# Attention output projection: fp16 high/low pairs replaced by single fp32 operands, with the semaphores that ordered them

A Trainium2 kernel in raw Bass, reviewed for correctness before it was run.

## The reference

~~~python
import numpy as np
import jax
import jax.numpy as jnp
def _softmax(x, axis=-1):
    return jax.nn.softmax(x, axis=axis)
def _gelu(x):
    return jax.nn.gelu(x, approximate=True)
def _silu(x):
    return jax.nn.silu(x)
def _sigmoid(x):
    return jax.nn.sigmoid(x)
def _layernorm(x, axis=-1, eps=1e-05):
    m = jnp.mean(x, axis=axis, keepdims=True)
    v = jnp.var(x, axis=axis, keepdims=True)
    return (x - m) / jnp.sqrt(v + eps)
def _scatter_add(tgt, idx, src, axis=0):
    return tgt.at[idx].add(src)
def _segment_sum(src, seg, n):
    return jax.ops.segment_sum(src, seg, n)
kernel_name = 'mk_lm_tower_d1_tok_ids1024_r4_1a19a5'
def setup_inputs(seed: int=0):
    np.random.seed(seed)
    _w = jnp.asarray
    def _rec_inputs():
        import jax
        import jax.numpy as jnp
        _rk = jax.random.key(seed)
        x = jax.random.randint(jax.random.fold_in(_rk, 1), (32, 128), 0, 28, jnp.int32)
        mask_BS_i1_0 = jnp.where(jnp.ones((32, 128), dtype=bool), 1, 0).astype(jnp.int32)
        return (x, mask_BS_i1_0)
    x, mask_BS_i1_0 = _rec_inputs()
    def _L0_tok_setup():
        import jax, jax.numpy as jnp
        import numpy as np
        WINDOW_SIZE = 3
        LN_EPS = 1e-05
        def _sliding_window_features(base_pca, mask_f):
            B, S, F = base_pca.shape
            h = WINDOW_SIZE // 2
            idx = jnp.arange(S)
            start = jnp.maximum(idx - h, 0)
            end = jnp.minimum(idx + h + 1, S)
            masked = base_pca * mask_f[..., None]
            csum = jnp.pad(jnp.cumsum(masked, axis=1), ((0, 0), (1, 0), (0, 0)))
            wsum = csum[:, end, :] - csum[:, start, :]
            mcs = jnp.pad(jnp.cumsum(mask_f, axis=1), ((0, 0), (1, 0)))
            lengths = jnp.maximum(mcs[:, end] - mcs[:, start], 1.0)
            return wsum / lengths[..., None]
        key = jax.random.key(seed)
        ks = jax.random.split(key, 8)
        B, S, V, E = (8, 1024, 28, 256)
        input_ids = jax.random.randint(ks[0], (B, S), 0, V, dtype=jnp.int64)
        attention_mask = jnp.ones((B, S), dtype=jnp.int32)
        emb = jax.random.normal(ks[1], (V, E), dtype=jnp.float32) * 0.02
        emb = emb.at[0].set(0.0)
        pca_lookup = jax.random.normal(ks[2], (V, 20), dtype=jnp.float32)
        proj_w = jax.random.normal(ks[3], (20, E), dtype=jnp.float32) * 0.2
        proj_b = jnp.zeros((E,), dtype=jnp.float32)
        fus_w = jax.random.normal(ks[4], (2 * E, E), dtype=jnp.float32) * 0.02
        fus_b = jnp.zeros((E,), dtype=jnp.float32)
        ln_g = jnp.ones((E,), dtype=jnp.float32)
        ln_b = jnp.zeros((E,), dtype=jnp.float32)
        return {'input_ids': input_ids, 'attention_mask': attention_mask, 'emb': emb, 'pca_lookup': pca_lookup, 'proj_w': proj_w, 'proj_b': proj_b, 'fus_w': fus_w, 'fus_b': fus_b, 'ln_g': ln_g, 'ln_b': ln_b}
    _L0_tok_all = _L0_tok_setup()
    _L0_tok_in = {k: v for k, v in _L0_tok_all.items() if k in ('emb', 'pca_lookup', 'proj_w', 'proj_b', 'fus_w', 'fus_b', 'ln_g', 'ln_b')}
    del _L0_tok_all
    def _L0_attn_setup():
        import jax, jax.numpy as jnp
        import numpy as np
        B, S, D = (4, 512, 256)
        H, K = (16, 64)
        EPS = 0.001
        key = jax.random.key(seed)
        ks = jax.random.split(key, 11)
        s = 0.02
        return {'x': jax.random.normal(ks[0], (B, S, D), jnp.float32), 'Wq': jax.random.normal(ks[1], (D, H, K), jnp.float32) * s, 'bq': jnp.zeros((H, K), jnp.float32), 'Wk': jax.random.normal(ks[2], (D, H, K), jnp.float32) * s, 'bk': jnp.zeros((H, K), jnp.float32), 'Wv': jax.random.normal(ks[3], (D, H, K), jnp.float32) * s, 'bv': jnp.zeros((H, K), jnp.float32), 'Wo': jax.random.normal(ks[4], (H, K, D), jnp.float32) * s, 'bo': jnp.zeros((D,), jnp.float32), 'gamma': jnp.ones((D,), jnp.float32), 'beta': jnp.zeros((D,), jnp.float32)}
    _L0_attn_all = _L0_attn_setup()
    _L0_attn_in = {k: v for k, v in _L0_attn_all.items() if k in ('Wq', 'bq', 'Wk', 'bk', 'Wv', 'bv', 'Wo', 'bo', 'gamma', 'beta')}
    del _L0_attn_all
    def _L0_ffn_setup():
        import jax, jax.numpy as jnp
        import numpy as np
        N_EXPERTS = 16
        TOPK = 2
        CAPACITY_FACTOR = 1.0
        EPS_GATE = 1e-06
        LN_EPS = 1e-05
        key = jax.random.key(seed)
        ks = jax.random.split(key, 8)
        B, S, D, F, E = (4, 512, 256, 1024, N_EXPERTS)
        Fp = F // E
        s = 0.02
        return {'x': jax.random.normal(ks[0], (B, S, D), dtype=jnp.float32), 'wg': s * jax.random.normal(ks[1], (D, E), dtype=jnp.float32), 'bg': jnp.zeros((E,), dtype=jnp.float32), 'w1': s * jax.random.normal(ks[2], (E, D, Fp), dtype=jnp.float32), 'b1': jnp.zeros((E, Fp), dtype=jnp.float32), 'w2': s * jax.random.normal(ks[3], (E, Fp, D), dtype=jnp.float32), 'b2': jnp.zeros((E, D), dtype=jnp.float32), 'gamma': jnp.ones((D,), dtype=jnp.float32), 'beta': jnp.zeros((D,), dtype=jnp.float32)}
    _L0_ffn_all = _L0_ffn_setup()
    _L0_ffn_in = {k: v for k, v in _L0_ffn_all.items() if k in ('wg', 'bg', 'w1', 'b1', 'w2', 'b2', 'gamma', 'beta')}
    del _L0_ffn_all
    return {'x': x, 'mask_BS_i1_0': mask_BS_i1_0, 'L0_tok_emb': _L0_tok_in['emb'], 'L0_tok_pca_lookup': _L0_tok_in['pca_lookup'], 'L0_tok_proj_w': _L0_tok_in['proj_w'], 'L0_tok_proj_b': _L0_tok_in['proj_b'], 'L0_tok_fus_w': _L0_tok_in['fus_w'], 'L0_tok_fus_b': _L0_tok_in['fus_b'], 'L0_tok_ln_g': _L0_tok_in['ln_g'], 'L0_tok_ln_b': _L0_tok_in['ln_b'], 'L0_attn_Wq': _L0_attn_in['Wq'], 'L0_attn_bq': _L0_attn_in['bq'], 'L0_attn_Wk': _L0_attn_in['Wk'], 'L0_attn_bk': _L0_attn_in['bk'], 'L0_attn_Wv': _L0_attn_in['Wv'], 'L0_attn_bv': _L0_attn_in['bv'], 'L0_attn_Wo': _L0_attn_in['Wo'], 'L0_attn_bo': _L0_attn_in['bo'], 'L0_attn_gamma': _L0_attn_in['gamma'], 'L0_attn_beta': _L0_attn_in['beta'], 'L0_ffn_wg': _L0_ffn_in['wg'], 'L0_ffn_bg': _L0_ffn_in['bg'], 'L0_ffn_w1': _L0_ffn_in['w1'], 'L0_ffn_b1': _L0_ffn_in['b1'], 'L0_ffn_w2': _L0_ffn_in['w2'], 'L0_ffn_b2': _L0_ffn_in['b2'], 'L0_ffn_gamma': _L0_ffn_in['gamma'], 'L0_ffn_beta': _L0_ffn_in['beta']}
def reference(x, mask_BS_i1_0, L0_tok_emb, L0_tok_pca_lookup, L0_tok_proj_w, L0_tok_proj_b, L0_tok_fus_w, L0_tok_fus_b, L0_tok_ln_g, L0_tok_ln_b, L0_attn_Wq, L0_attn_bq, L0_attn_Wk, L0_attn_bk, L0_attn_Wv, L0_attn_bv, L0_attn_Wo, L0_attn_bo, L0_attn_gamma, L0_attn_beta, L0_ffn_wg, L0_ffn_bg, L0_ffn_w1, L0_ffn_b1, L0_ffn_w2, L0_ffn_b2, L0_ffn_gamma, L0_ffn_beta):
    import jax
    import jax.numpy as jnp
    def _L0_tok_ref(input_ids, attention_mask, emb, pca_lookup, proj_w, proj_b, fus_w, fus_b, ln_g, ln_b):
        import jax, jax.numpy as jnp
        import numpy as np
        WINDOW_SIZE = 3
        LN_EPS = 1e-05
        def _sliding_window_features(base_pca, mask_f):
            B, S, F = base_pca.shape
            h = WINDOW_SIZE // 2
            idx = jnp.arange(S)
            start = jnp.maximum(idx - h, 0)
            end = jnp.minimum(idx + h + 1, S)
            masked = base_pca * mask_f[..., None]
            csum = jnp.pad(jnp.cumsum(masked, axis=1), ((0, 0), (1, 0), (0, 0)))
            wsum = csum[:, end, :] - csum[:, start, :]
            mcs = jnp.pad(jnp.cumsum(mask_f, axis=1), ((0, 0), (1, 0)))
            lengths = jnp.maximum(mcs[:, end] - mcs[:, start], 1.0)
            return wsum / lengths[..., None]
        token_embeds = emb[input_ids]
        base_pca = pca_lookup[input_ids]
        pca_feat = _sliding_window_features(base_pca, attention_mask.astype(jnp.float32))
        cont = pca_feat @ proj_w + proj_b
        combined = jnp.concatenate([token_embeds, cont], axis=-1)
        fused = combined @ fus_w + fus_b
        mu = jnp.mean(fused, axis=-1, keepdims=True)
        var = jnp.mean(jnp.square(fused - mu), axis=-1, keepdims=True)
        return (fused - mu) * jax.lax.rsqrt(var + LN_EPS) * ln_g + ln_b
    def _L0_attn_ref(x, Wq, bq, Wk, bk, Wv, bv, Wo, bo, gamma, beta):
        import jax, jax.numpy as jnp
        import numpy as np
        B, S, D = (4, 512, 256)
        H, K = (16, 64)
        EPS = 0.001
        q = jnp.einsum('bsd,dhk->bshk', x, Wq) + bq
        k = jnp.einsum('bsd,dhk->bshk', x, Wk) + bk
        v = jnp.einsum('bsd,dhk->bshk', x, Wv) + bv
        scale = 1.0 / jnp.sqrt(jnp.asarray(K, x.dtype))
        scores = jnp.einsum('bqhk,bshk->bhqs', q, k) * scale
        attn = jax.nn.softmax(scores, axis=-1)
        ctx = jnp.einsum('bhqs,bshk->bqhk', attn, v)
        attn_out = jnp.einsum('bqhk,hkd->bqd', ctx, Wo) + bo
        y = x + attn_out
        mu = jnp.mean(y, axis=-1, keepdims=True)
        var = jnp.mean(jnp.square(y - mu), axis=-1, keepdims=True)
        return (y - mu) * jax.lax.rsqrt(var + EPS) * gamma + beta
    def _L0_ffn_ref(x, wg, bg, w1, b1, w2, b2, gamma, beta):
        import jax, jax.numpy as jnp
        import numpy as np
        N_EXPERTS = 16
        TOPK = 2
        CAPACITY_FACTOR = 1.0
        EPS_GATE = 1e-06
        LN_EPS = 1e-05
        B, S, D = x.shape
        E = wg.shape[1]
        capacity = int(CAPACITY_FACTOR * B)
        scores = jax.nn.softmax(x @ wg + bg, axis=-1)
        _, top_i = jax.lax.top_k(scores, TOPK)
        mask = jax.nn.one_hot(top_i, E, dtype=scores.dtype).sum(-2)
        masked = scores * mask
        denom = masked.sum(0, keepdims=True) + EPS_GATE
        route = masked / denom * capacity
        route_e = jnp.transpose(route, (2, 0, 1))
        max_len = S // 2
        _, seq_ids = jax.lax.top_k(route_e, max_len)
        seq_ids = jnp.sort(seq_ids, axis=-1)
        b_idx = jnp.arange(B)[None, :, None]
        xg = x[b_idx, seq_ids]
        h = jnp.einsum('ebld,edf->eblf', xg, w1) + b1[:, None, None, :]
        h = jax.nn.gelu(h, approximate=False)
        out = jnp.einsum('eblf,efd->ebld', h, w2) + b2[:, None, None, :]
        outs = jnp.zeros_like(x).at[b_idx, seq_ids].add(out)
        z = x + outs
        mu = z.mean(-1, keepdims=True)
        var = ((z - mu) ** 2).mean(-1, keepdims=True)
        return (z - mu) / jnp.sqrt(var + LN_EPS) * gamma + beta
    h = _L0_tok_ref(x, mask_BS_i1_0, L0_tok_emb, L0_tok_pca_lookup, L0_tok_proj_w, L0_tok_proj_b, L0_tok_fus_w, L0_tok_fus_b, L0_tok_ln_g, L0_tok_ln_b)
    h = h + _L0_attn_ref(_layernorm(h, axis=-1), L0_attn_Wq, L0_attn_bq, L0_attn_Wk, L0_attn_bk, L0_attn_Wv, L0_attn_bv, L0_attn_Wo, L0_attn_bo, L0_attn_gamma, L0_attn_beta)
    h = h + _L0_ffn_ref(_layernorm(h, axis=-1), L0_ffn_wg, L0_ffn_bg, L0_ffn_w1, L0_ffn_b1, L0_ffn_w2, L0_ffn_b2, L0_ffn_gamma, L0_ffn_beta)
    return h
_drawn_inputs = setup_inputs
def setup_inputs(seed=0):
    import zlib
    import numpy as np
    out = dict(_drawn_inputs(seed))
    spreads = {'L0_tok_proj_b': (0.0, 0.1),
     'L0_tok_fus_b': (0.0, 0.1),
     'L0_tok_ln_g': (1.0, 0.2),
     'L0_tok_ln_b': (0.0, 0.1),
     'L0_attn_bq': (0.0, 0.8),
     'L0_attn_bk': (0.0, 0.8),
     'L0_attn_bv': (0.0, 0.1),
     'L0_attn_bo': (0.0, 0.1),
     'L0_attn_gamma': (1.0, 0.2),
     'L0_attn_beta': (0.0, 0.1),
     'L0_ffn_bg': (0.0, 0.1),
     'L0_ffn_b1': (0.0, 0.8),
     'L0_ffn_b2': (0.0, 0.1),
     'L0_ffn_gamma': (1.0, 0.2),
     'L0_ffn_beta': (0.0, 0.1)}
    factors = {'L0_attn_Wq': 8.0, 'L0_attn_Wk': 8.0}
    for name, (base, spread) in spreads.items():
        noise = np.random.default_rng([zlib.crc32(name.encode()), seed]).standard_normal(out[name].shape)
        drawn = base * np.exp(spread * noise) if base else spread * noise
        out[name] = jnp.asarray(drawn.astype(out[name].dtype))
    for name, factor in factors.items():
        out[name] = (out[name] * factor).astype(out[name].dtype)
    return out
~~~

## The kernel before

This version passed the check below.

Parts that the change does not touch are left out, as marked.

~~~python
from contextlib import ExitStack
import numpy as np
import concourse.bass as bass
from concourse import mybir
F32 = mybir.dt.float32
F16 = mybir.dt.float16
I32 = mybir.dt.int32
ALU = mybir.AluOpType
ACT = mybir.ActivationFunctionType
AX = mybir.AxisListType
P = 128
B, S, D = 32, 128, 256
V = 28
H, K = 16, 64
E, FP = 16, 64
KC = D // P
HD = H * K // P
NJ = E * FP // P
UD = 64
R2, ONE, SHIFT = 2 * V, 2 * V + 1, 2 * V + 2
GB = 4
NG = B // GB
TAKE = S // 2
T_SCALE = 16.0
G_SCALE = 16.0
Y_SCALE = 16.0
W_SCALE = 64.0
X_SCALE = 64.0
MASK_BIG = 32768.0
INPUTS = {
# ... lines 31 to 53 left out
def build(nc, d, out):
    with ExitStack() as ctx:
        def sb(name, shape, dt=F32, scope=ctx):
            return scope.enter_context(nc.sbuf_tensor("s_" + name, shape, dt))
        def sem(name):
            return ctx.enter_context(nc.semaphore(name))
# ... lines 60 to 62 left out
        ident = sb("ident", [P, P])
        g_b, b_b, be1_b, ga1_b, ga2_b, be2_b = (sb(n, [P, D]) for n in ("g_b", "b_b", "be1_b", "ga1_b", "ga2_b", "be2_b"))
        bg_b = sb("bg_b", [P, E])
        w1s = sb("w1s", [P, 2, KC, E * FP], F16)
        w2s = sb("w2s", [P, 2, NJ, D], F16)
        wgs = sb("wgs", [P, 2, KC, E], F16)
        b1T = sb("b1T", [P, NJ])
        b2s = sb("b2s", [P, D], F16)
        expert_of = sb("expert_of", [P, NJ, P], F16)
        mhalf = sb("mhalf", [P, B])
        eps_y, eps_x, eps_z = (sb(n, [P, 1]) for n in ("eps_y", "eps_x", "eps_z"))
        gp = sb("gp", [P, 2, 4, 2, UD], F16)
        zh, zl = sb("zh", [P, HD, D], F16), sb("zl", [P, HD, D], F16)
        mr = sb("mr", [P, D], F16)
        ub = sb("ub", [P, B, 2, P], F16)
        uf = sb("uf", [P, B, UD])
        ones = sb("ones", [P, UD])
        psum = [ctx.enter_context(nc.psum_tensor(f"ps{n}", [P, 512], F32)) for n in range(8)]
        met = sem("met")
        def both(t):
            return t.rearrange("p a b -> p (a b)")
        one = ctx.enter_context(ExitStack())
        def sb1(name, shape, dt=F32):
            return sb(name, shape, dt, one)
        stage = sb1("stage", [P, 4, 2048])
# ... lines 88 to 113 left out
        vh = sb1("vh", [P, B])
        r2, r12 = sb1("r2", [P, B]), sb1("r12", [P, B])
        in_tok, in_tab, in_row, in_qkv, in_qk_b, in_wo, in_w12, in_lnb, in_bo, in_b2 = (
            sem(n) for n in ("in_tok", "in_tab", "in_row", "in_qkv", "in_qk_b", "in_wo", "in_w12", "in_lnb", "in_bo",
                             "in_b2"))
        zeroed = sem("zeroed")
        ids_ok, hot_ok, masked_ok = sem("ids_ok"), sem("hot_ok"), sem("masked_ok")
        cnt_ready, len_ok, shares_ok = sem("cnt_ready"), sem("len_ok"), sem("shares_ok")
        pp_ready, lhs_ok, tab_ready = sem("pp_ready"), sem("lhs_ok"), sem("tab_ready")
        tab_step, tts_ok = sem("tab_step"), sem("tts_ok")
        m_ok, mt_ready, mt_ok = sem("m_ok"), sem("mt_ready"), sem("mt_ok")
        mhi_ok = sem("mhi_ok")
        qkv_ready, qkv_ok, g_ready, ghi_ok, glo_ok, z_ready, zhi_ok, z_ok = (
            sem(n) for n in ("qkv_ready", "qkv_ok", "g_ready", "ghi_ok", "glo_ok", "z_ready", "zhi_ok", "z_ok"))
        w_hi = sem("w_hi")
        st_a, t_a, hi_a, lo_a, f_a, sq_a = (sem(n) for n in ("st_a", "t_a", "hi_a", "lo_a", "f_a", "sq_a"))
        var_ok, r1_ok = sem("var_ok"), sem("r1_ok")
        f_b, h_b, bn_b, ag_b, mv_b, tok_b = (sem(n) for n in ("f_b", "h_b", "bn_b", "ag_b", "mv_b", "tok_b"))
        v2_ok, r2_ok, r12_ok, u_ok = sem("v2_ok"), sem("r2_ok"), sem("r12_ok"), sem("u_ok")
        st_c, t_c, hi_c, lo_c = (sem(n) for n in ("st_c", "t_c", "hi_c", "lo_c"))
        stage_w = stage[:].rearrange("p a (c n) -> p a c n", c=KC)
        wo_v = stage[:, 3, :].rearrange("p (c n) -> p c n", c=HD)
        w1_v = stage2[:, 0, :].rearrange("p (c n) -> p c n", c=KC)
        w2_v = stage2[:, 1, :].rearrange("p (c n) -> p c n", c=NJ)
        cnt_ps = [psum[0][:, 0:16 * (V + 1)].rearrange("p (b v) -> p b v", b=16),
                  psum[1][:, 0:16 * (V + 1)].rearrange("p (b v) -> p b v", b=16)]
        uf_g = uf[:].rearrange("p (g f) u -> p g f u", f=GB)
        ub_g = ub[:].rearrange("p (g f) a t -> p g f a t", f=GB)
        G_PARTS = [(hf, ab, m) for hf in range(2) for ab in range(2) for m in range(2)]
        Z_BANKS = [(0, 2), (1, 3), (4, 6), (5, 7)]
# ... lines 144 to 146 left out
        with nc.Block() as block:
# ... lines 148 to 173 left out
            def _(pool):
# ... lines 175 to 219 left out
                pool.wait_ge(mv_b, B)
                nc.gpsimd.tensor_scalar(var2[:], vh[:], 1e-5, None, ALU.add).then_inc(v2_ok, 1)
                pool.wait_ge(v2_ok, 1)
                nc.gpsimd.tensor_tensor(r2[:], var2[:], mhalf[:], ALU.pow).then_inc(r2_ok, 1)
# ... lines 224 to 230 left out
            def _(act):
                nc.scalar.preload_act_table(ACT.Exp)
                act.wait_ge(tab_step, 4)
                nc.scalar.activation(both(tts[0:UD]), both(tt[:]), ACT.Copy, scale=T_SCALE).then_inc(tts_ok, 1)
                def hi_part(g, t_sem, out_sem):
                    act.wait_ge(t_sem, g.val(1, 1))
                    nc.scalar.activation(ub_g[:, g.val(), :, 0, :], psum[2 + g.par][:].rearrange("p (f t) -> p f t", f=GB),
                                         ACT.Copy).then_inc(out_sem, 1)
                def squares(b, bank):
                    act.wait_ge(f_a, b.val(1, 1))
# ... lines 241 to 253 left out
                act.wait_ge(in_bo, 16)
                nc.scalar.activation(mr[0:UD, :], mbo[:], ACT.Copy, scale=Y_SCALE).then_inc(mhi_ok, 1)
                act.wait_ge(g_ready, 2)
                for hf, ab, m in G_PARTS:
                    nc.scalar.activation(gp[0:UD, hf, m::2, ab, :], g_part(hf, ab, m), ACT.Copy,
                                         scale=G_SCALE * K ** -0.5).then_inc(ghi_ok, 1)
                with act.Fori(0, NG // 2) as k:
                    for g in range(2):
# ... lines 262 to 264 left out
            def _(dve):
# ... lines 266 to 279 left out
                for c in range(KC):
                    nc.vector.tensor_copy(lhs_t[:, KC + c, 0:V], proj_bT[:, c:c + 1].to_broadcast([P, V])).then_inc(lhs_ok, 1)
                    nc.vector.tensor_copy(lhs_t[:, KC + c, V:2 * V], psum[7][:, c * V:(c + 1) * V]).then_inc(lhs_ok, 1)
                dve.wait_ge(cnt_ready, 1)
                for n in range(2):
                    nc.vector.tensor_scalar(cnt_len[:, 16 * n:16 * n + 16].rearrange("p (b o) -> p b o", o=1),
                                            cnt_ps[n][:, :, V:V + 1], 1.0, None, ALU.max).then_inc(len_ok, 1)
                dve.wait_ge(len_ok, 2)
                nc.vector.reciprocal(share[:], cnt_len[:]).then_inc(len_ok, 1)
# ... lines 289 to 297 left out
                dve.wait_ge(tab_step, 1)
                nc.vector.tensor_scalar(msum[0:2 * V, 1:2], msum[0:2 * V, 0:1], -1.0 / D, None, ALU.mult).then_inc(tab_step, 1)
                dve.wait_ge(tab_step, 2)
                nc.vector.tensor_scalar(tt[0:2 * V, 0, :], tab, msum[0:2 * V, 1:2], None, ALU.add).then_inc(tab_step, 1)
                dve.wait_ge(tab_step, 3)
                dve.wait_ge(in_row, 48)
                nc.vector.tensor_tensor(tt[0:2 * V, 1, :], tt[0:2 * V, 0, :], g_b[0:2 * V, :], ALU.mult).then_inc(tab_step, 1)
                dve.wait_ge(tts_ok, 1)
                nc.vector.scalar_tensor_tensor(out=both(tts[UD:P]), in0=both(tt[:]), scalar=T_SCALE, in1=both(tts[0:UD]),
                                               op0=ALU.mult, op1=ALU.subtract).then_inc(tts_ok, 1)
                dve.wait_ge(in_lnb, 16)
                nc.vector.tensor_copy(mb[0:2 * V, :], tt[0:2 * V, 1, :]).then_inc(tab_step, 1)
                dve.wait_ge(tab_step, 5)
                nc.vector.reduce_sum(msum[:, 2:3], mb[:], AX.X).then_inc(tab_step, 1)
                dve.wait_ge(tab_step, 6)
                nc.vector.tensor_scalar(msum[:, 3:4], msum[:, 2:3], -1.0 / D, None, ALU.mult).then_inc(tab_step, 1)
                dve.wait_ge(tab_step, 7)
                nc.vector.tensor_scalar(mbo[:], mb[:], msum[:, 3:4], None, ALU.add).then_inc(m_ok, 1)
                def lo_part(g, hi_sem, out_sem):
                    dve.wait_ge(hi_sem, g.val(1, 1))
                    nc.vector.tensor_tensor(ub_g[:, g.val(), :, 1, :],
                                            psum[2 + g.par][:].rearrange("p (f t) -> p f t", f=GB),
                                            ub_g[:, g.val(), :, 0, :], ALU.subtract).then_inc(out_sem, 1)
                with dve.Fori(0, NG // 2) as k:
                    for g in range(2):
                        lo_part(At(k, g), hi_a, lo_a)
                dve.wait_ge(mt_ready, 1)
                nc.vector.tensor_copy(both(mt[:]), psum[7][:, 0:KC * UD]).then_inc(mt_ok, 1)
                dve.wait_ge(mhi_ok, 1)
                nc.vector.scalar_tensor_tensor(out=mr[UD:P, :], in0=mbo[:], scalar=Y_SCALE, in1=mr[0:UD, :],
                                               op0=ALU.mult, op1=ALU.subtract).then_inc(mhi_ok, 1)
                dve.wait_ge(in_qk_b, 48)
                for n in range(3):
                    dve.wait_ge(qkv_ready, n + 1)
                    src = psum[4 + n][:].rearrange("p (c u) -> p c u", c=HD)
                    nc.vector.tensor_copy(qkv_t[:, n], src).then_inc(qkv_ok, 1)
                    dve.wait_ge(qkv_ok, 2 * n + 1)
                    nc.vector.tensor_copy(qkv_t[:, n, :, ONE:ONE + 1], bT[:, n, :].rearrange("p (c o) -> p c o", o=1))\
                        .then_inc(qkv_ok, 1)
                dve.wait_ge(ghi_ok, len(G_PARTS))
                for hf, ab, m in G_PARTS:
                    nc.vector.scalar_tensor_tensor(out=gp[UD:P, hf, m::2, ab, :], in0=g_part(hf, ab, m),
                                                   scalar=G_SCALE * K ** -0.5, in1=gp[0:UD, hf, m::2, ab, :],
                                                   op0=ALU.mult, op1=ALU.subtract).then_inc(glo_ok, 1)
                for n in range(4):
                    dve.wait_ge(z_ready, n + 1)
                    zc = slice(Z_BANKS[n][0], Z_BANKS[n][1] + 1, 2)
                    zp = psum[4 + n % 3][:].rearrange("p (a n) -> p a n", a=2)
                    nc.vector.tensor_scalar(zh[:, zc, :], zp, Y_SCALE, None, ALU.mult).then_inc(zhi_ok, 1)
                    dve.wait_ge(zhi_ok, n + 1)
                    nc.vector.scalar_tensor_tensor(out=zl[:, zc, :], in0=zp, scalar=Y_SCALE, in1=zh[:, zc, :],
                                                   op0=ALU.mult, op1=ALU.subtract).then_inc(z_ok, 1)
                dve.wait_ge(in_w12, 48)
                dve.wait_ge(in_b2, 16 * 8)
                dve.wait_ge(zeroed, 8)
                parts = ((both(w1s[:, 0]), both(w1s[:, 1]), stage2[:, 0, :]), (both(w2s[:, 0]), both(w2s[:, 1]), stage2[:, 1, :]),
                         (both(wgs[:, 0]), both(wgs[:, 1]), both(wg_f[:])))
                for n, (hi, lo, src) in enumerate(parts):
                    nc.vector.tensor_scalar(hi, src, W_SCALE, None, ALU.mult).then_inc(w_hi, 1)
                for r in (32, 64):
                    nc.vector.tensor_scalar(b2s[r:r + E, :], b2_f[r:r + E, :], W_SCALE, None, ALU.mult).then_inc(w_hi, 1)
                for n, (hi, lo, src) in enumerate(parts):
                    dve.wait_ge(w_hi, n + 1)
                    nc.vector.scalar_tensor_tensor(out=lo, in0=src, scalar=W_SCALE, in1=hi, op0=ALU.mult,
                                                   op1=ALU.subtract).then_inc(w_hi, 1)
                dve.wait_ge(w_hi, 5)
                nc.vector.scalar_tensor_tensor(out=b2s[64:64 + E, :], in0=b2_f[64:64 + E, :], scalar=W_SCALE,
                                               in1=b2s[64:64 + E, :], op0=ALU.mult, op1=ALU.subtract).then_inc(w_hi, 1)
                dve.wait_ge(r1_ok, 1)
                def h_of(b):
# ... lines 368 to 400 left out
            def _(pe):
# ... lines 402 to 413 left out
                for c in range(2 * KC):
                    nc.tensor.matmul(psum[6][0:UD, 0:D], lhs_t[:, c, :], fus_w[:, c, :], start=(c == 0), stop=False)
                nc.tensor.matmul(psum[6][0:UD, 0:D], row1[:], fus_b[:], start=False, stop=True).then_inc(tab_ready, 1)
                def transposes(g, staged, hi_sem, lo_sem, done):
                    pe.wait_ge(staged, g.val(2, 2))
# ... lines 419 to 455 left out
                for n in range(3):
                    for c in range(HD):
                        for kc in range(KC):
                            mm = nc.tensor.matmul(psum[4 + n][:, c * UD:(c + 1) * UD], stage_w[:, n, kc, c * P:(c + 1) * P],
                                                  mt[:, kc, :], start=(kc == 0), stop=(kc == KC - 1))
                    mm.then_inc(qkv_ready, 1)
                pe.wait_ge(qkv_ok, 6)
                for h in range(H):
                    k0 = K * (h % 2)
                    mm = nc.tensor.matmul(psum[h % 2][0:UD, (h // 2) * UD:(h // 2 + 1) * UD], qkv_t[k0:k0 + K, 0, h // 2, :],
                                          qkv_t[k0:k0 + K, 1, h // 2, :], start=True, stop=True)
                    if h >= H - 2:
                        mm.then_inc(g_ready, 1)
                pe.wait_ge(in_wo, 16)
                for n, chunks in enumerate(Z_BANKS):
                    if n >= 3:
                        pe.wait_ge(z_ok, n - 2)
                    for m, p in enumerate(chunks):
                        for ab in range(2):
                            h = 8 * (p // 4) + 4 * ab + p % 4
                            k0 = K * (h % 2)
                            mm = nc.tensor.matmul(psum[4 + n % 3][ab * UD:(ab + 1) * UD, m * D:(m + 1) * D],
                                                  qkv_t[k0:k0 + K, 2, h // 2, :], wo_v[k0:k0 + K, h // 2, :],
                                                  start=True, stop=True)
                    mm.then_inc(z_ready, 1)
                pe.wait_ge(z_ok, 4)
                for b in range(GB):
                    table_rows(At(0, b), 4 + b, 1, f_b)
# ... lines 484 to 494 left out
        xt_all = sb("xt_all", [P, B, 2, KC, P], F16)
        two = ctx.enter_context(ExitStack())
        def sb2(name, shape, dt=F32):
            return sb(name, shape, dt, two)
        uh, ul = sb2("uh", [P, B, UD], F16), sb2("ul", [P, B, UD], F16)
        qh, ql = sb2("qh", [P, 2, 2, 4, P], F16), sb2("ql", [P, 2, 2, 4, P], F16)
        pf = sb2("pf", [P, 4, 512])
        ph, pl = sb2("ph", [P, 2, H, P], F16), sb2("pl", [P, 2, H, P], F16)
        mx = sb2("mx", [P, 2, H])
        mrow = sb2("mrow", [H, 2, P], F16)
        rsum = sb2("rsum", [P, 2, 8])
        cn = sb2("cn", [P, 2, 4, P])
        cth, ctl = sb2("cth", [P, 2, HD, P], F16), sb2("ctl", [P, 2, HD, P], F16)
        bsy, mvy = sb2("bsy", [P, 2, 6]), sb2("mvy", [P, 2, 2])
        vy, ry = sb2("vy", [P, 2]), sb2("ry", [P, 2])
        ytmp = sb2("ytmp", [P, 2, D])
        bsx = sb2("bsx", [P, 2, 6])
        vx, rx, negm = sb2("vx", [P, 2]), sb2("rx", [P, 2]), sb2("negm", [P, 2])
        xc = sb2("xc", [P, 2, D])
        A, ST, CB, MISC, YB = psum[0:2], psum[2:4], psum[4:6], psum[6], psum[7]
        shift_in = [sem(f"shift_in{n}") for n in range(2)]
        uh_ok, ul_ok = sem("uh_ok"), sem("ul_ok")
        q_ready, sm_ready, st_ready, mt2_ready, pv_ready, t_ready, y_ready, xt_ready, lg_ready = (
            sem(n) for n in ("q_ready", "sm_ready", "st_ready", "mt2_ready", "pv_ready", "t_ready", "y_ready", "xt_ready",
                             "lg_ready"))
        qhi_done, exp_done, phi_done, chi_done, mrow_done, xhi_done = (
            sem(n) for n in ("qhi_done", "exp_done", "phi_done", "chi_done", "mrow_done", "xhi_done"))
        qlo_done, max_done, rs_done, cn_done, clo_done, bsy_done, ystat, y_read, h2_done, bsx_done, xstat, xlo_done, lg_done = (
            sem(n) for n in ("qlo_done", "max_done", "rs_done", "cn_done", "clo_done", "bsy_done", "ystat", "y_read", "h2_done",
                             "bsx_done", "xstat", "xlo_done", "lg_done"))
        plo_done, vy_done, ry_done, vx_done, rx_done, neg_done, x_done = (
            sem(n) for n in ("plo_done", "vy_done", "ry_done", "vx_done", "rx_done", "neg_done", "x_done"))
        def flat(t):
            return t.rearrange("p t q -> p (t q)")
        def has(b):
            return 0 <= b < B
        STEPS = range(-2, B + 3)
        with nc.Block() as block:
            @block.sync
            def _(sp):
                def shift_rows(b):
# ... lines 536 to 543 left out
            def _(pool):
                nc.gpsimd.tensor_copy(uh[:], uf[:]).then_inc(uh_ok, 1)
                pool.wait_ge(uh_ok, 1)
                nc.gpsimd.tensor_tensor(ul[:], uf[:], uh[:], ALU.subtract).then_inc(ul_ok, 1)
                def probs_lo(b, j):
                    pool.wait_ge(phi_done, 4 * b + j + 1)
                    if b >= 2:
                        pool.wait_ge(pv_ready, 2 * (b - 2) + j // 2 + 1)
                    nc.gpsimd.tensor_tensor(flat(pl[:, b % 2, 4 * j:4 * j + 4, :]), pf[:, j, :],
                                            flat(ph[:, b % 2, 4 * j:4 * j + 4, :]), ALU.subtract).then_inc(plo_done, 1)
                def root_y(b):
                    p = b % 2
                    pool.wait_ge(ystat, b + 1)
                    nc.gpsimd.tensor_tensor(vy[:, p:p + 1], mvy[:, p, 1:2], eps_y[:], ALU.add).then_inc(vy_done, 1)
                    pool.wait_ge(vy_done, b + 1)
                    nc.gpsimd.tensor_tensor(ry[:, p:p + 1], vy[:, p:p + 1], mhalf[:, 0:1], ALU.pow).then_inc(ry_done, 1)
                def x_rows(b):
                    p = b % 2
                    pool.wait_ge(xstat, b + 1)
                    nc.gpsimd.tensor_tensor(vx[:, p:p + 1], mvx[:, b, 1:2], eps_x[:], ALU.add).then_inc(vx_done, 1)
                    nc.gpsimd.tensor_scalar(negm[:, p:p + 1], mvx[:, b, 0:1], -1.0, 0.0, ALU.mult, ALU.add).then_inc(neg_done, 1)
# ... lines 565 to 584 left out
            def _(act):
                nc.scalar.preload_act_table(ACT.Exp)
                def q_hi(b, hf):
                    act.wait_ge(q_ready, 2 * b + hf + 1)
                    if b >= 2:
                        act.wait_ge(st_ready, 2 * (b - 2) + hf + 1)
                    nc.scalar.activation(flat(qh[:, b % 2, hf]), A[hf][:], ACT.Copy, scale=1.0 / G_SCALE).then_inc(qhi_done, 1)
                def exps(b, j):
                    act.wait_ge(st_ready, 2 * b + j // 2 + 1)
                    if b >= 1:
                        act.wait_ge(plo_done, 4 * (b - 1) + j + 1)
                    nc.scalar.activation(pf[:, j, :], ST[j % 2][:], ACT.Exp).then_inc(exp_done, 1)
                def probs_hi(b, j):
                    act.wait_ge(exp_done, 4 * b + j + 1)
                    if b >= 2:
                        act.wait_ge(pv_ready, 2 * (b - 2) + j // 2 + 1)
                    nc.scalar.activation(flat(ph[:, b % 2, 4 * j:4 * j + 4, :]), pf[:, j, :], ACT.Copy).then_inc(phi_done, 1)
                def context_hi(b, hf):
                    act.wait_ge(t_ready, 2 * b + hf + 1)
                    if b >= 2:
                        act.wait_ge(y_ready, b - 1)
                    nc.scalar.activation(flat(cth[:, b % 2, 4 * hf:4 * hf + 4, :]), CB[hf][:], ACT.Copy).then_inc(chi_done, 1)
                def max_row(b):
                    act.wait_ge(mt2_ready, b + 1)
                    if b >= 2:
                        act.wait_ge(shift_in[b % 2], 32 * (b // 2))
                    nc.scalar.activation(mrow[:, b % 2, :], MISC[0:H, 0:P], ACT.Copy, scale=-1.0).then_inc(mrow_done, 1)
                def x_hi(b):
                    act.wait_ge(xt_ready, b + 1)
                    nc.scalar.activation(xt_all[:, b, 0].rearrange("p c t -> p (c t)"), MISC[:, 0:D], ACT.Copy)\
                        .then_inc(xhi_done, 1)
                for i in STEPS:
                    if has(i + 1):
                        q_hi(i + 1, 1)
# ... lines 619 to 638 left out
            def _(dve):
                def q_lo(b, hf):
# ... lines 641 to 643 left out
                    nc.vector.scalar_tensor_tensor(out=flat(ql[:, b % 2, hf]), in0=A[hf][:], scalar=1.0 / G_SCALE,
                                                   in1=flat(qh[:, b % 2, hf]), op0=ALU.mult, op1=ALU.subtract)\
                        .then_inc(qlo_done, 1)
                def maxima(b, hf):
                    for ab in range(2):
# ... lines 649 to 652 left out
                        nc.vector.tensor_reduce(mx[:, b % 2, c:c + 4], A[ab][:].rearrange("p (h k) -> p h k", h=4), AX.X,
                                                ALU.max).then_inc(max_done, 1)
                def context(b, hf):
                    dve.wait_ge(pv_ready, 2 * b + hf + 1)
                    c = CB[hf][:].rearrange("p (h u) -> p h u", u=UD)
                    r = rsum[:, hf].rearrange("p (h o) -> p h o", o=1)
                    nc.vector.reciprocal(r, c[:, :, ONE:ONE + 1]).then_inc(rs_done, 1)
                    dve.wait_ge(rs_done, 2 * b + hf + 1)
                    if b >= 1:
                        dve.wait_ge(t_ready, 2 * (b - 1) + hf + 1)
                    nc.vector.tensor_tensor(cn[:, hf].rearrange("p t (a u) -> p (t a) u", u=UD), c,
                                            r.to_broadcast([P, 8, UD]), ALU.mult).then_inc(cn_done, 1)
                def context_lo(b, hf):
                    dve.wait_ge(chi_done, 2 * b + hf + 1)
                    if b >= 2:
                        dve.wait_ge(y_ready, b - 1)
                    nc.vector.tensor_tensor(flat(ctl[:, b % 2, 4 * hf:4 * hf + 4, :]), CB[hf][:],
                                            flat(cth[:, b % 2, 4 * hf:4 * hf + 4, :]), ALU.subtract).then_inc(clo_done, 1)
                def output_stats(b):
                    dve.wait_ge(y_ready, b + 1)
                    nc.vector.bn_stats(bsy[:, b % 2, :], YB[:, 0:D]).then_inc(bsy_done, 1)
                    dve.wait_ge(bsy_done, b + 1)
                    if b >= 2:
                        dve.wait_ge(h2_done, b - 1)
                    nc.vector.bn_aggr(mvy[:, b % 2, :], bsy[:, b % 2, :]).then_inc(ystat, 1)
                def y_scaled(b):
                    dve.wait_ge(ystat, b + 1)
                    nc.vector.scalar_tensor_tensor(out=ytmp[:, b % 2, :], in0=YB[:, 0:D], scalar=mvy[:, b % 2, 0:1],
                                                   in1=ga1_b[:], op0=ALU.subtract, op1=ALU.mult).then_inc(y_read, 1)
                def h2(b):
                    dve.wait_ge(y_read, b + 1)
                    dve.wait_ge(ry_done, b + 1)
                    nc.vector.scalar_tensor_tensor(out=tok[:, b, :], in0=ytmp[:, b % 2, :], scalar=ry[:, b % 2:b % 2 + 1],
                                                   in1=tok[:, b, :], op0=ALU.mult, op1=ALU.add).then_inc(h2_done, 1)
                def x_stats(b):
                    dve.wait_ge(h2_done, b + 1)
                    nc.vector.bn_stats(bsx[:, b % 2, :], tok[:, b, :]).then_inc(bsx_done, 1)
                    dve.wait_ge(bsx_done, b + 1)
                    nc.vector.bn_aggr(mvx[:, b, :], bsx[:, b % 2, :]).then_inc(xstat, 1)
                def x_lo(b):
                    dve.wait_ge(xhi_done, b + 1)
                    nc.vector.tensor_tensor(xt_all[:, b, 1].rearrange("p c t -> p (c t)"), MISC[:, 0:D],
                                            xt_all[:, b, 0].rearrange("p c t -> p (c t)"), ALU.subtract).then_inc(xlo_done, 1)
                def logits_out(b):
                    dve.wait_ge(lg_ready, b + 1)
                    nc.vector.tensor_scalar(lg[:, b, :], YB[:, D:D + E], 1.0 / W_SCALE, None, ALU.mult).then_inc(lg_done, 1)
                for i in STEPS:
                    if has(i + 1):
# ... lines 701 to 708 left out
                        context(i - 1, 0)
                    if has(i - 2):
                        h2(i - 2)
                    if has(i - 1):
                        context(i - 1, 1)
                    if has(i - 2):
                        x_stats(i - 2)
                    if has(i + 1):
                        maxima(i + 1, 1)
                    if has(i - 3):
                        x_lo(i - 3)
                        logits_out(i - 3)
                    if has(i - 1):
                        context_lo(i - 1, 0)
                        context_lo(i - 1, 1)
                    if has(i + 2):
                        q_lo(i + 2, 0)
            @block.tensor
            def _(pe):
                def q_rows(b, hf):
                    if b >= 1:
                        pe.wait_ge(max_done, 4 * (b - 1) + 3 + hf)
                    for t in range(4):
                        for part in range(2):
                            mm = nc.tensor.matmul(A[hf][:, t * P:(t + 1) * P], gp[:, hf, t].rearrange("p a u -> p (a u)"),
                                                  ub[:, b, part, :], start=(part == 0), stop=(part == 1))
                    mm.then_inc(q_ready, 1)
                def score_rows(b, hf):
                    if hf == 0:
                        pe.wait_ge(qlo_done, 2 * b + 2)
                    else:
                        pe.wait_ge(max_done, 4 * b + 2)
                    for t in range(4):
                        for ab in range(2):
# ... lines 743 to 750 left out
                        pe.wait_ge(exp_done, 4 * b + 2 * hf)
                    for n, (part, q) in enumerate(((0, qh), (0, ql), (1, qh))):
                        for ab in range(2):
                            r = slice(ab * UD, ab * UD + UD)
                            mm = nc.tensor.matmul(ST[ab][:], ub[r, b, part, :], flat(q[r, b % 2, hf]),
                                                  start=(n == 0), stop=(n == 2))
                    mm.then_inc(st_ready, 1)
                def values(b, hf):
                    if b == 0 and hf == 0:
                        pe.wait_ge(ul_ok, 1)
                    pe.wait_ge(plo_done, 4 * b + 2 * hf + 2)
                    if b >= 1:
                        pe.wait_ge(clo_done, 2 * (b - 1) + hf + 1)
                    for t in range(4):
                        for ab in range(2):
                            c = (2 * t + ab) * UD
                            h = 8 * hf + 4 * ab + t
                            for n, (p, u) in enumerate(((ph, uh), (ph, ul), (pl, uh))):
                                mm = nc.tensor.matmul(CB[hf][:, c:c + UD], p[:, b % 2, h, :], u[:, b, :],
                                                      start=(n == 0), stop=(n == 2))
                    mm.then_inc(pv_ready, 1)
                def turn(b, hf):
                    pe.wait_ge(cn_done, 2 * b + hf + 1)
                    for t in range(4):
                        tp = nc.tensor.transpose(CB[hf][:, t * P:(t + 1) * P], cn[:, hf, t, :], ident[:])
                    tp.then_inc(t_ready, 1)
                def output(b, hf):
                    pe.wait_ge(clo_done, 2 * b + hf + 1)
                    for p in range(4 * hf, 4 * hf + 4):
                        for c, zz in ((cth, zh), (cth, zl), (ctl, zh)):
                            nc.tensor.matmul(YB[:, 0:D], c[:, b % 2, p, :], zz[:, p, :], start=(p == 0 and c is cth and zz is zh),
                                             stop=False)
                def residual(b):
                    for part in range(2):
                        mm = nc.tensor.matmul(YB[:, 0:D], ub[:, b, part, :], mr[:], start=False, stop=(part == 1))
                    mm.then_inc(y_ready, 1)
                def x_cols(b):
                    pe.wait_ge(x_done, b + 1)
                    pe.wait_ge(mrow_done, min(b + 4, B))
                    if b >= 1:
                        pe.wait_ge(xlo_done, b)
                    for c in range(KC):
                        tp = nc.tensor.transpose(MISC[:, c * P:(c + 1) * P], xc[:, b % 2, c * P:(c + 1) * P], ident[:])
                    tp.then_inc(xt_ready, 1)
                def logits(b):
                    pe.wait_ge(xlo_done, b + 1)
                    pe.wait_ge(y_read, min(b + 2, B))
                    if b >= 1:
                        pe.wait_ge(lg_done, b)
                    n = 0
                    for c in range(KC):
# ... lines 802 to 806 left out
                def maxima_cols(b):
                    pe.wait_ge(max_done, 4 * b + 4)
                    if b >= 1:
                        pe.wait_ge(mrow_done, b)
                    if b >= 4:
                        pe.wait_ge(xlo_done, b - 3)
                    nc.tensor.transpose(MISC[0:H, 0:P], mx[:, b % 2, :], ident[:]).then_inc(mt2_ready, 1)
                for i in STEPS:
                    if has(i + 1):
# ... lines 816 to 827 left out
                    if has(i - 3):
                        logits(i - 3)
                    if has(i - 1):
                        turn(i - 1, 0)
                        turn(i - 1, 1)
                    if has(i + 1):
                        maxima_cols(i + 1)
                    if has(i + 2):
                        q_rows(i + 2, 0)
                    if has(i - 1):
                        if i >= 2:
                            pe.wait_ge(y_read, i - 1)
                        if i >= 4:
                            pe.wait_ge(lg_done, i - 3)
                        output(i - 1, 0)
                    if has(i + 2):
                        q_rows(i + 2, 1)
                    if has(i - 1):
                        output(i - 1, 1)
                        residual(i - 1)
        two.close()
        b2_rows = (32, 64)
        takes = sb("takes", [P, B, S], F16)
        three = ctx.enter_context(ExitStack())
        def sb3(name, shape, dt=F32):
            return sb(name, shape, dt, three)
# ... lines 854 to 857 left out
        NT = B * E // P
# ... lines 859 to 869 left out
        with nc.Block() as block:
# ... lines 871 to 894 left out
            def _(dve):
# ... lines 896 to 925 left out
                dve.wait_ge(rt_ready, 1)
                nc.vector.tensor_copy(both(rt[:]), psum[0][:]).then_inc(rt_ok, 1)
                for r in range(TAKE // 8):
                    for n in range(NT):
# ... lines 930 to 937 left out
                dve.wait_ge(repl_ok, NT * TAKE // 8)
                nc.vector.tensor_scalar(both(chosen[:]), both(rt[:]), -1.0, None, ALU.is_equal).then_inc(chosen_ok, 1)
                nc.vector.tensor_scalar(both(unchosen[:]), both(rt[:]), 0.0, -MASK_BIG, ALU.is_ge, ALU.mult)\
                    .then_inc(chosen_ok, 1)
# ... lines 942 to 950 left out
        NH = 4
# ... lines 952 to 963 left out
        HB, ZB = psum[0:NH], psum[4:6]
# ... lines 965 to 979 left out
        with nc.Block() as block:
# ... lines 981 to 1008 left out
            def _(pool):
                pool.wait_ge(vcol_ok, 1)
                nc.gpsimd.tensor_scalar(vx_all[:], vcol[:], 1e-5, None, ALU.add).then_inc(vxa_ok, 1)
                pool.wait_ge(vxa_ok, 1)
                nc.gpsimd.tensor_tensor(rx_all[:], vx_all[:], mhalf[:], ALU.pow).then_inc(rxa_ok, 1)
# ... lines 1014 to 1029 left out
            def _(act):
                nc.scalar.preload_act_table(ACT.Gelu)
                def step(g, now, res):
                    if not now:
                        return
                    for j in range(NJ):
# ... lines 1036 to 1040 left out
                        if g.from_(2) and j == 0:
                            act.wait_ge(z_ready4, g.val(GB, -GB))
                        nc.scalar.activation(hid[:, g.par, 0, j, :], bank[:], ACT.Copy).then_inc(ghi_done, 1)
                groups(act, step)
            @block.vector
# ... lines 1046 to 1128 left out
def kernel(x, mask_BS_i1_0, L0_tok_emb, L0_tok_pca_lookup, L0_tok_proj_w, L0_tok_proj_b, L0_tok_fus_w, L0_tok_fus_b,
# ... lines 1130 to 1160 left out
    arrays["iota"] = np.tile(np.arange(V, dtype=np.float32), (P, 1))
    arrays["countdown"] = np.tile(np.arange(E, 0, -1, dtype=np.float32), (P, 1))
# ... lines 1163 to 1169 left out
    for name, (shape, dt) in INPUTS.items():
        arrays["in_" + name] = arrays.pop(name)
        aps[name] = nc.dram_tensor("in_" + name, shape, dt, kind="ExternalInput").ap()
    out = nc.dram_tensor("out", [B, S, D], F32, kind="ExternalOutput").ap()
# ... lines 1174 to 1177 left out
~~~

## The change

The projection of the attention context by the folded value/output matrix `z` used three fp16 matmuls per head pair, over `cth`/`ctl` and `zh`/`zl`. The change keeps both operands in fp32 (`ctx_t`, `z`) and issues one matmul per head pair. That removes the vector-engine residual passes `context_lo` and the second `z` pass, along with the semaphores `clo_done` and `zhi_ok`. The tensor engine now waits on the scalar engine's `chi_done`, and the wait on `lg_done` before `YB` is reused is raised by one batch.

~~~diff
--- before.py
+++ after.py
@@ -71,9 +71,9 @@
         expert_of = sb("expert_of", [P, NJ, P], F16)
         mhalf = sb("mhalf", [P, B])
         eps_y, eps_x, eps_z = (sb(n, [P, 1]) for n in ("eps_y", "eps_x", "eps_z"))
         gp = sb("gp", [P, 2, 4, 2, UD], F16)
-        zh, zl = sb("zh", [P, HD, D], F16), sb("zl", [P, HD, D], F16)
+        z = sb("z", [P, HD, D])
         mr = sb("mr", [P, D], F16)
         ub = sb("ub", [P, B, 2, P], F16)
         uf = sb("uf", [P, B, UD])
         ones = sb("ones", [P, UD])
@@ -122,10 +122,10 @@
         pp_ready, lhs_ok, tab_ready = sem("pp_ready"), sem("lhs_ok"), sem("tab_ready")
         tab_step, tts_ok = sem("tab_step"), sem("tts_ok")
         m_ok, mt_ready, mt_ok = sem("m_ok"), sem("mt_ready"), sem("mt_ok")
         mhi_ok = sem("mhi_ok")
-        qkv_ready, qkv_ok, g_ready, ghi_ok, glo_ok, z_ready, zhi_ok, z_ok = (
-            sem(n) for n in ("qkv_ready", "qkv_ok", "g_ready", "ghi_ok", "glo_ok", "z_ready", "zhi_ok", "z_ok"))
+        qkv_ready, qkv_ok, g_ready, ghi_ok, glo_ok, z_ready, z_ok = (
+            sem(n) for n in ("qkv_ready", "qkv_ok", "g_ready", "ghi_ok", "glo_ok", "z_ready", "z_ok"))
         w_hi = sem("w_hi")
         st_a, t_a, hi_a, lo_a, f_a, sq_a = (sem(n) for n in ("st_a", "t_a", "hi_a", "lo_a", "f_a", "sq_a"))
         var_ok, r1_ok = sem("var_ok"), sem("r1_ok")
         f_b, h_b, bn_b, ag_b, mv_b, tok_b = (sem(n) for n in ("f_b", "h_b", "bn_b", "ag_b", "mv_b", "tok_b"))
@@ -340,14 +340,11 @@
                                                    scalar=G_SCALE * K ** -0.5, in1=gp[0:UD, hf, m::2, ab, :],
                                                    op0=ALU.mult, op1=ALU.subtract).then_inc(glo_ok, 1)
                 for n in range(4):
                     dve.wait_ge(z_ready, n + 1)
-                    zc = slice(Z_BANKS[n][0], Z_BANKS[n][1] + 1, 2)
-                    zp = psum[4 + n % 3][:].rearrange("p (a n) -> p a n", a=2)
-                    nc.vector.tensor_scalar(zh[:, zc, :], zp, Y_SCALE, None, ALU.mult).then_inc(zhi_ok, 1)
-                    dve.wait_ge(zhi_ok, n + 1)
-                    nc.vector.scalar_tensor_tensor(out=zl[:, zc, :], in0=zp, scalar=Y_SCALE, in1=zh[:, zc, :],
-                                                   op0=ALU.mult, op1=ALU.subtract).then_inc(z_ok, 1)
+                    nc.vector.tensor_scalar(z[:, Z_BANKS[n][0]:Z_BANKS[n][1] + 1:2, :],
+                                            psum[4 + n % 3][:].rearrange("p (a n) -> p a n", a=2),
+                                            Y_SCALE, None, ALU.mult).then_inc(z_ok, 1)
                 dve.wait_ge(in_w12, 48)
                 dve.wait_ge(in_b2, 16 * 8)
                 dve.wait_ge(zeroed, 8)
                 parts = ((both(w1s[:, 0]), both(w1s[:, 1]), stage2[:, 0, :]), (both(w2s[:, 0]), both(w2s[:, 1]), stage2[:, 1, :]),
@@ -503,9 +500,9 @@
         mx = sb2("mx", [P, 2, H])
         mrow = sb2("mrow", [H, 2, P], F16)
         rsum = sb2("rsum", [P, 2, 8])
         cn = sb2("cn", [P, 2, 4, P])
-        cth, ctl = sb2("cth", [P, 2, HD, P], F16), sb2("ctl", [P, 2, HD, P], F16)
+        ctx_t = sb2("ctx_t", [P, 2, HD, P])
         bsy, mvy = sb2("bsy", [P, 2, 6]), sb2("mvy", [P, 2, 2])
         vy, ry = sb2("vy", [P, 2]), sb2("ry", [P, 2])
         ytmp = sb2("ytmp", [P, 2, D])
         bsx = sb2("bsx", [P, 2, 6])
@@ -518,10 +515,10 @@
             sem(n) for n in ("q_ready", "sm_ready", "st_ready", "mt2_ready", "pv_ready", "t_ready", "y_ready", "xt_ready",
                              "lg_ready"))
         qhi_done, exp_done, phi_done, chi_done, mrow_done, xhi_done = (
             sem(n) for n in ("qhi_done", "exp_done", "phi_done", "chi_done", "mrow_done", "xhi_done"))
-        qlo_done, max_done, rs_done, cn_done, clo_done, bsy_done, ystat, y_read, h2_done, bsx_done, xstat, xlo_done, lg_done = (
-            sem(n) for n in ("qlo_done", "max_done", "rs_done", "cn_done", "clo_done", "bsy_done", "ystat", "y_read", "h2_done",
+        qlo_done, max_done, rs_done, cn_done, bsy_done, ystat, y_read, h2_done, bsx_done, xstat, xlo_done, lg_done = (
+            sem(n) for n in ("qlo_done", "max_done", "rs_done", "cn_done", "bsy_done", "ystat", "y_read", "h2_done",
                              "bsx_done", "xstat", "xlo_done", "lg_done"))
         plo_done, vy_done, ry_done, vx_done, rx_done, neg_done, x_done = (
             sem(n) for n in ("plo_done", "vy_done", "ry_done", "vx_done", "rx_done", "neg_done", "x_done"))
         def flat(t):
@@ -602,9 +599,9 @@
                 def context_hi(b, hf):
                     act.wait_ge(t_ready, 2 * b + hf + 1)
                     if b >= 2:
                         act.wait_ge(y_ready, b - 1)
-                    nc.scalar.activation(flat(cth[:, b % 2, 4 * hf:4 * hf + 4, :]), CB[hf][:], ACT.Copy).then_inc(chi_done, 1)
+                    nc.scalar.activation(flat(ctx_t[:, b % 2, 4 * hf:4 * hf + 4, :]), CB[hf][:], ACT.Copy).then_inc(chi_done, 1)
                 def max_row(b):
                     act.wait_ge(mt2_ready, b + 1)
                     if b >= 2:
                         act.wait_ge(shift_in[b % 2], 32 * (b // 2))
@@ -661,14 +658,8 @@
                     if b >= 1:
                         dve.wait_ge(t_ready, 2 * (b - 1) + hf + 1)
                     nc.vector.tensor_tensor(cn[:, hf].rearrange("p t (a u) -> p (t a) u", u=UD), c,
                                             r.to_broadcast([P, 8, UD]), ALU.mult).then_inc(cn_done, 1)
-                def context_lo(b, hf):
-                    dve.wait_ge(chi_done, 2 * b + hf + 1)
-                    if b >= 2:
-                        dve.wait_ge(y_ready, b - 1)
-                    nc.vector.tensor_tensor(flat(ctl[:, b % 2, 4 * hf:4 * hf + 4, :]), CB[hf][:],
-                                            flat(cth[:, b % 2, 4 * hf:4 * hf + 4, :]), ALU.subtract).then_inc(clo_done, 1)
                 def output_stats(b):
                     dve.wait_ge(y_ready, b + 1)
                     nc.vector.bn_stats(bsy[:, b % 2, :], YB[:, 0:D]).then_inc(bsy_done, 1)
                     dve.wait_ge(bsy_done, b + 1)
@@ -717,11 +708,8 @@
                         maxima(i + 1, 1)
                     if has(i - 3):
                         x_lo(i - 3)
                         logits_out(i - 3)
-                    if has(i - 1):
-                        context_lo(i - 1, 0)
-                        context_lo(i - 1, 1)
                     if has(i + 2):
                         q_lo(i + 2, 0)
             @block.tensor
             def _(pe):
@@ -759,9 +747,9 @@
                     if b == 0 and hf == 0:
                         pe.wait_ge(ul_ok, 1)
                     pe.wait_ge(plo_done, 4 * b + 2 * hf + 2)
                     if b >= 1:
-                        pe.wait_ge(clo_done, 2 * (b - 1) + hf + 1)
+                        pe.wait_ge(chi_done, 2 * (b - 1) + hf + 1)
                     for t in range(4):
                         for ab in range(2):
                             c = (2 * t + ab) * UD
                             h = 8 * hf + 4 * ab + t
@@ -774,13 +762,11 @@
                     for t in range(4):
                         tp = nc.tensor.transpose(CB[hf][:, t * P:(t + 1) * P], cn[:, hf, t, :], ident[:])
                     tp.then_inc(t_ready, 1)
                 def output(b, hf):
-                    pe.wait_ge(clo_done, 2 * b + hf + 1)
+                    pe.wait_ge(chi_done, 2 * b + hf + 1)
                     for p in range(4 * hf, 4 * hf + 4):
-                        for c, zz in ((cth, zh), (cth, zl), (ctl, zh)):
-                            nc.tensor.matmul(YB[:, 0:D], c[:, b % 2, p, :], zz[:, p, :], start=(p == 0 and c is cth and zz is zh),
-                                             stop=False)
+                        nc.tensor.matmul(YB[:, 0:D], ctx_t[:, b % 2, p, :], z[:, p, :], start=(p == 0), stop=False)
                 def residual(b):
                     for part in range(2):
                         mm = nc.tensor.matmul(YB[:, 0:D], ub[:, b, part, :], mr[:], start=False, stop=(part == 1))
                     mm.then_inc(y_ready, 1)
@@ -836,10 +822,10 @@
                         q_rows(i + 2, 0)
                     if has(i - 1):
                         if i >= 2:
                             pe.wait_ge(y_read, i - 1)
-                        if i >= 4:
-                            pe.wait_ge(lg_done, i - 3)
+                        if i >= 3:
+                            pe.wait_ge(lg_done, min(i - 2, B))
                         output(i - 1, 0)
                     if has(i + 2):
                         q_rows(i + 2, 1)
                     if has(i - 1):
~~~

## The check

The check is the build for the chip, then a run in the instruction-level simulator with its race detector on. The run must end, and the outputs must be finite and agree with the reference within bounds. The ways it can end:

A. it passes
B. a data race: two accesses to the same memory (SBUF, PSUM or DRAM) that nothing orders, a PSUM bank conflict among them
C. a semaphore race: a wait that different increments can meet, or an increment or clear that is not ordered with a wait and can change what the wait sees
D. deadlock or hang: instructions wait on each other for ever, whether the build finds the cycle, the simulator stops, or the run times out
E. NaN or inf turns up in an output or on the way
F. wrong values: finite, but they differ from the reference by more than the check allows
G. a read of memory that was never written or still holds another tile's data, or an access out of bounds
H. the build refuses the kernel: no space, an operand or instruction that the hardware rules do not allow, or a check of the builder such as low-precision accumulation
I. the chip stops the program with an error

## The review, before the run

The main risk is that `clo_done` carried more order than its name says. `context_lo` came late in the vector engine's step, so PE's wait on it also covered everything the vector engine had issued earlier. Each such access now needs a wait that still covers it.

**`YB`, the least trusted place.** In step i PE runs `logits(i-3)` into `YB[:, D:D+E]`, then `output(i-1, 0)` into `YB[:, 0:D]` of the same bank.
- The vector engine reads the logits in `logits_out(i-3)`. The old wait `lg_done, i - 3` covers only batches up to i-4. The read of i-3 was covered because `context_lo(i-1, 0)` followed `logits_out(i-3)`.
- `chi_done` comes from the scalar engine and does not cover it. The new `pe.wait_ge(lg_done, min(i - 2, B))` does: i=3 waits for 1, which is batch 0, and i=32 waits for 30, which is batch 29. Before i=3 no logits exist.
- The `bn_stats` and `y_scaled` reads of `YB` are covered by `y_read, i - 1`, since `y_scaled` waits on `ystat`.
- `logits(b)` still waits on `y_read` and `lg_done, b`.

**Deadlock.** The raised wait was already implied by the old `clo_done` wait, and `chi_done` precedes what `clo_done` required. `logits_out(i-3)` needs `lg_ready` and `xhi_done`, both fed by PE work placed before `output`. `maxima(i+1, 1)` must also finish before `maxima_cols(i+1)`, which precedes `output`. No new edge closes a cycle.

**`CB` banks.** The chain is `values`, `context` (vector engine), `turn`, `context_hi` (scalar engine), next `values`.
- `values(b, hf)` waits `chi_done >= 2(b-1)+hf+1`, exactly the count after `context_hi(b-1, hf)`.
- `context_hi` waits `t_ready`, which follows `cn_done`, so the vector engine's read is finished too.
- With `context_lo` gone, nothing reads `CB` after `chi_done`.

**`ctx_t`.** It has two slots by `b % 2`. The write for b waits `y_ready, b - 1`, so `residual(b-2)`, and with it PE's reads of that slot, are done. PE reads half `hf` after `chi_done >= 2b+hf+1`. There are 64 increments from one in-order engine, with no second source.

**Other vector-engine reuse.**
- `rsum` and `cn`: `pv_ready(b, hf)` still implies `cn_done(b-1, hf)`, by way of `chi_done`, `t_ready` and `turn`.
- `MISC`: `maxima_cols(i+1)` waits `xlo_done >= i-2`, which includes batch i-3. `x_cols` waits `xlo_done` and `mrow_done`.
- `A`: guarded by `max_done` and `qlo_done`, unchanged.
- `mvy` and `ytmp`: guarded by `h2_done`.

**`z` in the first block.** One `tensor_scalar` per n increments `z_ok`, four in total. n=3 reuses bank 4 after `z_ok >= 1`, and PE then waits for 4. The slices 0:3:2, 1:4:2, 4:7:2 and 5:8:2 cover all eight chunks. The second block starts after the first has ended.

**Space and names.** `z` takes 8×256×4 = 8192 bytes per partition, as the two fp16 halves did. `ctx_t` takes 2×8×128×4 = 8192, also equal. The semaphore tuples match, 7 to 7 and 12 to 12. A second tensor named "z" in the omitted last phase would be a concern, but nothing shown creates one.

**Matmul legality.** Both operands are fp32, stationary 128 columns and moving 256. The kernel already runs fp32 with 128 stationary columns (qkv) and with 256 moving columns (`fus_w`). The group starts once, at `p == 0`, and the fp16 residual matmuls finish it. PSUM accumulates in fp32 whatever the operand dtype (the Trainium skill, "TensorE: Matmul & The Clock Gate"), so mixing the two in one group is sound.

**Numerics.** `Y_SCALE` stays in `z` and in `mr`, so the scale of `YB` is unchanged. The old form dropped the low×low product; fp32 operands should be at least as accurate. A flipped top-2 expert choice is conceivable but improbable.

Chances: A 0.89, B 0.03, C 0.01, D 0.01, E 0.005, F 0.025, G 0.005, H 0.02, I 0.005.

Forecast: A.

## The result

The version passed the check. It also gave the right result on a Trainium2 chip.

## An earlier try

An earlier version of this change failed with a data race:

~~~text
PsumBankConflict: PSUM bank conflict (core 0): PE WRITE(ps7) and the earlier DVE READ(ps7) both use PSUM bank 7, partitions 0-31, and nothing orders them: the earlier instruction is DVE instruction #256 and engine PE is only synchronized with DVE instructions through #255. Two engines may not access one 2048-byte PSUM bank within the same 32-partition quadrant at the same time, reads included and whether or not their bytes overlap (here partitions 0-127 on DVE and 0-127 on PE): the bank is one single-ported RAM per partition and the hardware does not arbitrate. On trn2 the NEFF runs to completion and NRT reports TRAINIUM_NC_ERROR_TYPE_PSUM_COLLISION (NRT_EXEC_COMPLETED_WITH_ERR, code 1004), a colliding read can return corrupted data and a colliding Activation or DVE write is mostly dropped; measured for every pairing of a PE write, an Activation read or write and a DVE read or write in one block, clean across quadrants and across banks. Order the two with a semaphore wait, or put them on different banks. (neuron-cc's scheduler fences such pairs, in a pass concourse does not run; Tile serializes the accesses to each PSUM bank.)
[cut]
~~~

From that version to this one:

~~~diff
--- before.py
+++ after.py
@@ -817,20 +817,20 @@
                         turn(i - 1, 0)
                         turn(i - 1, 1)
                     if has(i + 1):
                         maxima_cols(i + 1)
                     if has(i + 2):
                         q_rows(i + 2, 0)
                     if has(i - 1):
                         if i >= 2:
                             pe.wait_ge(y_read, i - 1)
-                        if i >= 4:
-                            pe.wait_ge(lg_done, i - 3)
+                        if i >= 3:
+                            pe.wait_ge(lg_done, min(i - 2, B))
                         output(i - 1, 0)
                     if has(i + 2):
                         q_rows(i + 2, 1)
                     if has(i - 1):
                         output(i - 1, 1)
                         residual(i - 1)
         two.close()
         b2_rows = (32, 64)
         takes = sb("takes", [P, B, S], F16)
~~~

## Why

**The `YB` bank decided it.** Bank 7 holds two things: the output sum in `YB[:, 0:D]` and the gate logits in `YB[:, D:D+E]`. In step i the tensor engine runs `logits(i-3)` and later `output(i-1, 0)`. The vector engine reads the logits in `logits_out(i-3)`. The columns differ but the bank is the same, so that read must finish before `output` writes.

In the old code the wait that did this was `pe.wait_ge(clo_done, 2 * b + hf + 1)`. The vector engine issued `context_lo(i-1, 0)` after `logits_out(i-3)`, so the count also covered the logits read. The explicit `lg_done, i - 3` reached only batch i-4 and was never enough alone. After the change `output` waits on `chi_done`, which comes from the scalar engine and says nothing about `logits_out(i-3)`.

The earlier try kept `if i >= 4:` and `lg_done, i - 3`. The race detector stopped it with a PE write and a vector-engine read on bank 7, synchronized "through #255" with the culprit at "#256". That fits the code: `logits(b)` waits `xlo_done, b + 1`, and `x_lo(i-3)` is called directly before `logits_out(i-3)`. The instruction numbers were not counted out to a trip. The only difference in the passing version is `pe.wait_ge(lg_done, min(i - 2, B))` under `if i >= 3:`.

**The count.** `logits_out` increments `lg_done` once per batch, so batch i-3 is finished at i-2. At i=3 the wait is for 1, batch 0. At i=32, the last step with `has(i - 1)`, it is for 30, batch 29. The `min` never binds. Keeping `i >= 4` with the new count would leave batch 0's read unordered at i=3 (not run).

**The `CB` banks.** For one half the chain is `values`, `context`, `turn`, `context_hi`, next `values`. With `context_lo` gone, `context_hi` is the last reader. `values` waits `chi_done, 2 * (b - 1) + hf + 1`, the count after that reader for the previous batch. A wait on `t_ready` would not by itself cover that reader. Here PE has also already waited for the same count in `output(b-1, hf)`, which stands before `values(b, hf)` in its program: `values(b, hf)` needs the `turn(b-1, hf)` of step b, and the printed rest of that step ends with `output(b-1, 1)` and `residual(b-1)`.

**`ctx_t`.** The slot is `b % 2`. `context_hi` waits `y_ready, b - 1`, which the last matmul of `residual(b-2)` gives, after both halves of `output(b-2)`. PE reads a half only after `chi_done` counts that half.

**`z`.** `z_ok` now rises once per pass, as before. `z_ok, n - 2` at n=3 protects the reuse of bank 4, and `z_ok, 4` stands before the remaining work. The four slices cover chunks 0 to 7.

**Numbers.** `Y_SCALE` is still applied in `z` and in `mr`, so all terms of the sum share one scale. The start flag is set once, at `p == 0`, and the fp16 residual matmuls add to the same group. Leaving `start=True` on every p would discard earlier terms (not run).

**Not settled.** The runs do not show the error margin against the old three-term form, or whether the new form is faster. Apart from the looser `lg_done` wait of the earlier try, no run tests a wait by leaving it out or loosening it. The order of the calls on lines marked as left out is vouched for only by the passing run.

## On a chip

The result states that this version was also right on a Trainium2 chip, so fp32 operands in this sum are not left open for the inputs run. A correct chip run is weak evidence of ordering in itself, since two unordered accesses may simply not meet in time. The Trainium skill's "PSUM — Partial Sum Buffer" says that the hardware does not arbitrate bank collisions but raises an error when one happens, so the ordering rests on the waits in the code and on the race detector.

## The review in hindsight

The forecast was right. The deciding step was the opening premise that PE's wait on `clo_done` "also covered everything the vector engine had issued earlier", followed by the `YB` count. The review stated that `lg_done, i - 3` reaches only batch i-4, that `chi_done` "does not cover it", and that `min(i - 2, B)` does, with values at i=3 and i=32. The earlier try failed at that bank for lack of that wait, so the place called least trusted was the right one.

The check for deadlock was also to the point: the raised wait asks for nothing that the old `clo_done` wait did not already imply.

One point was stated more firmly than the printed lines allow. "The kernel already runs fp32 with 128 stationary columns (qkv)" and the `fus_w` comparison rest partly on tensors whose declarations are left out above: the stationary operand of qkv is a view of the printed fp32 `stage`, but `mt`, `lhs_t` and `fus_w` are not shown. The passing build settles the legality of the new matmul.

## What to carry to other kernels

When an instruction and its semaphore are removed, list every earlier access of that engine that the old wait covered by program order, and find for each the wait that still covers it. A replacement semaphore from another engine does not cover them by program order; it covers an access when a chain of waits leads from that access to the increment, as `chi_done` here covers `context` through `cn_done` and `t_ready` but not `logits_out`. In PSUM count by bank and quadrant: disjoint columns read by one engine and written by another still need an order. Check an existing explicit wait for being one trip too loose, since the removed one may have hidden it.
